# A change to a kernel

A Trainium2 kernel in raw Bass. Each change is traced through the code before it is run; then its result is given, and at the end why.

## The inputs

The reference program's inputs, by name, type and shape:

~~~text
x: float32 [128, 32, 128]
ctx_1024: float32 [128, 257, 128]
fside_BxS2_0: float32 [128, 257]
itok_BxS2_0_99: int32 [128, 257]
mask_1x1xSxS2_fk1: float32 [1, 1, 32, 257]
L0_xattn_Wq: float32 [128, 128]
L0_xattn_bq: float32 [128]
L0_xattn_Wk: float32 [128, 128]
L0_xattn_bk: float32 [128]
L0_xattn_Wv: float32 [128, 128]
L0_xattn_bv: float32 [128]
L0_xattn_Wo: float32 [128, 128]
L0_xattn_bo: float32 [128]
L0_attn_time_decay: float32 [128]
L0_attn_time_first: float32 [128]
L0_attn_key_w: float32 [128, 128]
L0_attn_value_w: float32 [128, 128]
L0_attn_recep_w: float32 [128, 128]
L0_attn_out_w: float32 [128, 128]
L0_ffn_gate_w: float32 [128, 24]
L0_ffn_gate_b: float32 [24]
L0_ffn_w1: float32 [24, 128, 512]
L0_ffn_b1: float32 [24, 512]
L0_ffn_w2: float32 [24, 512, 128]
L0_ffn_b2: float32 [24, 128]
L1_xattn_wq_w: float32 [128, 128]
L1_xattn_wq_b: float32 [128]
L1_xattn_wk_w: float32 [128, 128]
L1_xattn_wk_b: float32 [128]
L1_xattn_wv_w: float32 [128, 128]
L1_xattn_wv_b: float32 [128]
L1_xattn_dense_w: float32 [128, 128]
L1_xattn_dense_b: float32 [128]
L1_attn_Wq: float32 [128, 512]
L1_attn_Wkv: float32 [128, 1024]
L1_attn_Wo: float32 [512, 128]
L1_attn_bo: float32 [128]
L1_attn_rel_emb: float32 [32, 8]
L1_ffn_W_exp: float32 [128, 512]
L1_ffn_b_exp: float32 [512]
L1_ffn_up_weights: float32 [9, 256, 2, 2]
L1_ffn_up_bias: float32 [512]
L1_ffn_down_weights: float32 [9, 256, 2, 2]
L1_ffn_W_con: float32 [512, 128]
L1_ffn_b_con: float32 [128]
L1_ffn_down_bias: float32 [128]
L2_xattn_wq: float32 [128, 128]
L2_xattn_bq: float32 [128]
L2_xattn_wk: float32 [128, 128]
L2_xattn_bk: float32 [128]
L2_xattn_wv: float32 [128, 128]
L2_xattn_bv: float32 [128]
L2_xattn_wo: float32 [128, 128]
L2_xattn_bo: float32 [128]
L2_attn_segment_pos: int32 [8, 512]
L2_attn_a_param: float32 [128]
L2_attn_ig_w: float32 [8, 16, 16]
L2_attn_ig_b: float32 [8, 16]
L2_attn_ag_w: float32 [8, 16, 16]
L2_attn_ag_b: float32 [8, 16]
L2_ffn_Wr: float32 [128, 8]
L2_ffn_W1: float32 [8, 128, 512]
L2_ffn_b1: float32 [8, 512]
L2_ffn_W2: float32 [8, 512, 128]
L2_ffn_b2: float32 [8, 128]
L2_ffn_fw1: float32 [128, 512]
L2_ffn_fb1: float32 [512]
L2_ffn_fw2: float32 [512, 128]
L2_ffn_fb2: float32 [128]
L3_xattn_Wq: float32 [128, 128]
L3_xattn_Wk: float32 [128, 128]
L3_xattn_Wv: float32 [128, 128]
L3_xattn_Wo: float32 [128, 128]
L3_xattn_bo: float32 [128]
L3_attn_in_proj_w: float32 [384, 128]
L3_attn_in_proj_b: float32 [384]
L3_attn_out_proj_w: float32 [128, 128]
L3_attn_out_proj_b: float32 [128]
L3_ffn_gate_w: float32 [8, 128]
L3_ffn_expert_w1: float32 [8, 128, 256]
L3_ffn_expert_w2: float32 [8, 256, 128]
L3_ffn_ln_gamma: float32 [128]
L3_ffn_ln_beta: float32 [128]
~~~

## The kernel

This version passes the check below. Parts that the changes do not touch are left out, as marked.

~~~python
from contextlib import ExitStack
import concourse.bass as bass
from concourse import mybir
F32 = mybir.dt.float32
I32 = mybir.dt.int32
ACT = mybir.ActivationFunctionType
ALU = mybir.AluOpType
AX = mybir.AxisListType
P = 128
NB = 128
S = 32
KEYS = 257
# ... lines 13 to 16 left out
GROUPS = TILES // GT
# ... lines 18 to 44 left out
SIGNALS = ["dve_passed", "pe_passed", "act_passed", "dve_step", "act_step", "pool_step",
           "var_ready", "rstd_ready", "stat_ready", "xn_ready", "xd_ready", "xnT_psum", "xnT_ready",
           "proj_psum0", "proj_psum1", "proj_psum2", "proj_done0", "proj_done1", "proj_done2",
           "q_built", "v_turned", "v_built", "scores", "centred", "exp_ready", "sums_ready", "probs_ready", "pT_ready",
           "av_psum", "heads_ready", "y_psum", "x_added",
           "kv_psum", "k_psum", "k_ready", "v_ready", "s_summed", "exp_done", "pT_psum", "a_ready",
           "o_ready", "pb_ready", "pl_psum", "pl_ready", "pT2_psum", "pT2_ready",
# ... lines 52 to 55 left out
        self.sem, self.base, self.unit = sem, base, unit
# ... lines 57 to 100 left out
def program(nc, T, out):
    with ExitStack() as ctx:
# ... lines 103 to 105 left out
        B = [ctx.enter_context(nc.psum_tensor(f"bank{i}", [P, 512], F32)) for i in range(8)]
        X = sb("X", [P, TILES, P])
# ... lines 108 to 136 left out
        with ExitStack() as c1, nc.Block() as block:
# ... lines 138 to 142 left out
            def _(sp):
                sp.dma_start(V[:], T["vecs"]).then_inc(vecs_loaded.sem, 16)
                for dst, src in ((X, xt), (C, T["consts"])):
# ... lines 146 to 165 left out
            def _(dve):
# ... lines 167 to 193 left out
                st_.link(dve.tensor_copy(decay[:, :, 1:S], ex[:, 2, 0:S - 1].unsqueeze(1).to_broadcast([P, 16, S - 1])))
# ... lines 195 to 201 left out
        def norm(add_back=False, XN=None, fetch=None, jobs=(), gates=()):
            with ExitStack() as c2:
# ... lines 204 to 234 left out
                def _(dve):
                    st_ = Steps(dve, sig, "dve_step")
                    st_.count(dve.memset(nhalf[:], -0.5))
                    for h in range(2):
                        hs = slice(h * HT, (h + 1) * HT)
                        for t in range(h * HT, (h + 1) * HT):
                            st_.count(dve.bn_stats(st[:, t:t + 1, :], X[:, t:t + 1, :]))
# ... lines 242 to 256 left out
                    for k in range(GROUPS):
                        if NA + k < GROUPS:
                            for j in range(GT):
                                t = (NA + k) * GT + j
                                ins = dve.tensor_scalar(xn[:, t, :], X[:, t, :], mean[:, t:t + 1], rstd[:, t:t + 1],
# ... lines 262 to 271 left out
                    if add_back:
                        for g in range(GROUPS):
                            wait_normed(dve, g)
                            xg = X[:, g * GT:(g + 1) * GT, :]
# ... lines 276 to 278 left out
                def _(act):
                    for k in range(GROUPS + 3):
                        if k < NA:
                            act.wait_ge(*stat_ready(1 if k < GROUPS // 2 else 2))
                            for t in range(k * GT, (k + 1) * GT):
                                ins = act.activation(xn[:, t, :], X[:, t, :], ACT.Identity, bias=nmr[:, t:t + 1], scale=rstd[:, t:t + 1])
# ... lines 285 to 313 left out
        def project(jobs):
            psum = [sig(f"proj_psum{j}", 8) for j in range(len(jobs))]
            done = [sig(f"proj_done{j}", 8) for j in range(len(jobs))]
            with nc.Block() as block:
                @block.tensor
                def _(pe):
                    with pe.Fori(0, GROUPS // 2) as i:
                        for q in range(2):
                            g = i * 2 + q
                            for j, (dst, wt, src, bias, scale) in enumerate(jobs):
                                pe.wait_ge(*done[j](g - 1))
                                pe.matmul(B[2 * j + q][:], wt, src[:, bass.ds(g * GW, GW)],
                                          start=True, stop=True).then_inc(psum[j].sem, 1)
                @block.vector
                def _(dve):
                    with dve.Fori(0, GROUPS // 2) as i:
                        for q in range(2):
                            g = i * 2 + q
                            for j in (0, 2):
                                if j < len(jobs):
                                    dst, wt, src, bias, scale = jobs[j]
                                    dve.wait_ge(*psum[j](g + 1))
                                    dve.tensor_scalar(dst[:, bass.ds(g * GW, GW)], B[2 * j + q][:], bias, scale,
                                                      ALU.add, ALU.mult).then_inc(done[j].sem, 1)
                if len(jobs) > 1:
                    assert jobs[1][4] == 1.0
                    @block.scalar
                    def _(act):
                        with act.Fori(0, GROUPS // 2) as i:
                            for q in range(2):
                                g = i * 2 + q
                                act.wait_ge(*psum[1](g + 1))
                                act.activation(jobs[1][0][:, bass.ds(g * GW, GW)], B[2 + q][:], ACT.Identity,
                                               bias=jobs[1][3]).then_inc(done[1].sem, 1)
        def attn16(name, src, bv, bo, causal):
            with ExitStack() as c2:
# ... lines 350 to 368 left out
                pT_ready, av_psum = sig("pT_ready", 32), sig("av_psum", 32)
                heads_ready, y_psum, x_added = sig("heads_ready", 32), sig("y_psum", 32), sig("x_added", 32)
# ... lines 371 to 373 left out
                N = TILES
                def masked(eng, dst, srcap, mask):
                    return eng.tensor_tensor(dst, srcap.unsqueeze(2).to_broadcast([P, BPT, 4, S]),
                                             mask.unsqueeze(1).unsqueeze(3).to_broadcast([P, BPT, 4, S]), ALU.mult)
# ... lines 378 to 382 left out
                def _(pool):
                    def stages(t, q, ok):
                        pool.wait_ge(*scores(t - 1))
                        tok = bass.ds(t * P, P)
# ... lines 387 to 395 left out
                def _(pe):
                    def stages(t, q, ok):
# ... lines 398 to 411 left out
                        if ok(u):
                            pe.wait_ge(*pT_ready(u + 1))
# ... lines 414 to 421 left out
                        if ok(u):
                            pe.wait_ge(*heads_ready(u + 1))
                            pe.wait_ge(*x_added(u - 1))
# ... lines 425 to 428 left out
                            ins.then_inc(y_psum.sem, 1)
                    run(pe, stages, 2)
                @block.scalar
                def _(act):
                    def stages(t, q, ok):
# ... lines 434 to 437 left out
                        if ok(u):
# ... lines 439 to 441 left out
                            act.wait_ge(*y_psum(u - 1))
# ... lines 443 to 448 left out
                def _(dve):
# ... lines 450 to 456 left out
                    def turn(t, q):
                        dve.wait_ge(*v_built(t - 1))
                        dve.transpose(vt[:, q, :], VT[:, bass.ds(t * P, P)]).then_inc(v_turned.sem, 1)
                    def stages(t, q, ok):
                        if ok(t):
# ... lines 462 to 465 left out
                            st_.link(dve.tensor_reduce(mx[:, q, :], sv, AX.X, ALU.max))
                            dve.tensor_tensor(sv, sv, mx[:, q, :].unsqueeze(2).to_broadcast([P, 16, S]),
                                              ALU.subtract).then_inc(centred.sem, 1)
                        u, z = t - 3, 1 - q
                        if ok(u):
                            dve.wait_ge(*y_psum(u + 1))
                            xt_ = X[:, bass.ds(u, 1), :]
                            dve.tensor_tensor(xt_, xt_, B[4 + z][:, 0:P].unsqueeze(1), ALU.add).then_inc(x_added.sem, 1)
                        if ok(t + 1):
                            turn(t + 1, 1 - q)
                        if ok(t):
                            dve.wait_ge(*exp_ready(t + 1))
                            sv = SB[t % 4][:].rearrange("p (g k) -> p g k", k=S)
                            st_.link(dve.tensor_reduce(sm[:, q, :], sv, AX.X, ALU.add))
                            st_.link(dve.reciprocal(sm[:, q, :], sm[:, q, :]))
                            dve.tensor_tensor(e[:, q, :].rearrange("p (g k) -> p g k", k=S), sv,
                                              sm[:, q, :].unsqueeze(2).to_broadcast([P, 16, S]), ALU.mult).then_inc(e_normed.sem, 1)
                            dve.wait_ge(*e_normed(t + 1))
                            dve.wait_ge(*av_psum(t - 1))
                            dve.transpose(pt[:, q, :], e[:, q, :]).then_inc(pT_ready.sem, 1)
                    run(dve, stages, 3)
                    st_.close()
        def rwkv():
            with ExitStack() as c2:
# ... lines 490 to 497 left out
                y_psum, x_added = sig("y_psum", 8), sig("x_added", 8)
                block = c2.enter_context(nc.Block())
                def per_batch(ap, n):
                    return ap.unsqueeze(1).to_broadcast([P, 16, n])
                @block.vector
                def _(dve):
# ... lines 504 to 506 left out
                    for k in range(GROUPS + 1):
                        g, q = k, k % 2
                        if g < GROUPS:
# ... lines 510 to 514 left out
                            dve.wait_ge(*y_psum(g - 1))
# ... lines 516 to 520 left out
                        if g >= 0:
                            dve.wait_ge(*y_psum(g + 1))
                            xg = X[:, g * GT:(g + 1) * GT, :]
                            dve.tensor_tensor(xg, xg, B[g % 2][:].rearrange("p (t d) -> p t d", t=GT), ALU.add).then_inc(x_added.sem, 1)
                    st_.close()
                @block.tensor
                def _(pe):
                    for g in range(GROUPS):
                        q = g % 2
                        pe.wait_ge(*scan_ready(g + 1))
                        pe.wait_ge(*x_added(g - 1))
# ... lines 532 to 534 left out
                        ins.then_inc(y_psum.sem, 1)
        def rglru():
            with ExitStack() as c2:
# ... lines 538 to 547 left out
                scan_ready, y_psum, x_added = sig("scan_ready", 8), sig("y_psum", 8), sig("x_added", 8)
# ... lines 549 to 556 left out
                def _(act):
# ... lines 558 to 563 left out
                    for g in range(GROUPS):
# ... lines 565 to 567 left out
                        act.wait_ge(*y_psum(g - 1))
# ... lines 569 to 571 left out
                def _(dve):
# ... lines 573 to 581 left out
                    for k in range(GROUPS + 1):
# ... lines 583 to 594 left out
                        if g >= 0:
                            dve.wait_ge(*y_psum(g + 1))
                            xg = X[:, g * GT:(g + 1) * GT, :]
                            dve.tensor_tensor(xg, xg, B[g % 2][:].rearrange("p (t d) -> p t d", t=GT), ALU.add).then_inc(x_added.sem, 1)
                    st_.close()
                @block.tensor
                def _(pe):
                    for g in range(GROUPS):
                        q = g % 2
                        pe.wait_ge(*scan_ready(g + 1))
                        pe.wait_ge(*x_added(g - 1))
                        for j in range(GT):
                            ins = pe.transpose(B[q][:, j * P:(j + 1) * P], p[:, q, j * P:(j + 1) * P], ident)
                        ins.then_inc(y_psum.sem, 1)
        def gate_logits(G, E, gw, bias_row):
            with ExitStack() as c2:
# ... lines 611 to 624 left out
                def _(dve):
                    st_ = Steps(dve, sig, "dve_step")
                    for h in range(2):
# ... lines 628 to 632 left out
                        if bias_row is not None:
                            st_.count(dve.tensor_tensor(g, lg, bias[:].unsqueeze(1).to_broadcast([P, HT_, E]), ALU.add))
# ... lines 635 to 638 left out
        def bc(ap, E):
            return ap.unsqueeze(2).to_broadcast([P, TILES, E])
        def pick(st_, dve, G, m, hot, E, tmp):
            rev = const("rev")[:, 0:E].unsqueeze(1).to_broadcast([P, TILES, E])
            st_.link(dve.tensor_reduce(m[:], G, AX.X, ALU.max))
            st_.link(dve.tensor_tensor(hot, G, bc(m[:], E), ALU.is_equal))
            st_.link(dve.tensor_tensor(hot, hot, rev, ALU.mult))
            st_.link(dve.tensor_reduce(tmp[:], hot, AX.X, ALU.max))
            st_.link(dve.tensor_tensor(hot, hot, bc(tmp[:], E), ALU.is_equal))
        def route(kind, E, gw, bias_row, chosen):
            with ExitStack() as c2:
# ... lines 650 to 676 left out
                def _(dve):
# ... lines 678 to 691 left out
                    else:
                        st_.link(dve.tensor_reduce(m1[:], G[:], AX.X, ALU.max))
                        dve.tensor_tensor(G[:], G[:], bc(m1[:], E), ALU.subtract).then_inc(a_done.sem, 1)
                        dve.wait_ge(*b_done(1))
                        st_.link(dve.tensor_reduce(m1[:], G[:], AX.X, ALU.add))
# ... lines 697 to 704 left out
                    if kind == "capacity":
# ... lines 706 to 738 left out
                        st_.link(dve.tensor_reduce(g2[:], h2[:], AX.X, ALU.add))
                    st_.close()
        def experts(E, FC, Y, Cmb, w1, b1, w2, ready=None):
            with ExitStack() as c2:
# ... lines 743 to 754 left out
                down_psum, x_added = sig("down_psum", steps), sig("x_added", steps)
# ... lines 756 to 769 left out
                def _(sp):
                    def body(e, h, s, last):
                        sp.wait_ge(*down_psum(8 * (e - 1)))
                        sp.dma_start(W1[:, s, :], w1[bass.ds(e, 1)].rearrange("e p f -> p (e f)")).then_inc(w_loaded[s].sem, 16)
                        sp.dma_start(B1[:, s, :], b1[bass.ds(e, 1)].rearrange("e p c -> p (e c)")).then_inc(w_loaded[s].sem, 16)
                        sp.dma_start(W2[:, s], w2[bass.ds(e, 1)].rearrange("e (c p) n -> p (e c) n", p=P)).then_inc(w_loaded[s].sem, 16)
# ... lines 776 to 778 left out
                def _(pe):
                    def up(e, g, q, s):
                        for c in range(FC):
# ... lines 782 to 784 left out
                            pe.matmul(bank[:], W1[:, s, c * P:(c + 1) * P], XNT[:, bass.ds(g * GW, GW)],
                                      start=True, stop=True).then_inc(up_psum.sem, 1)
                    def down(e, g, q, s):
                        n = e * GROUPS + g
                        pe.wait_ge(*gelu_ready((n + 1) * FC))
                        pe.wait_ge(*x_added(n - 1))
# ... lines 791 to 826 left out
                def _(dve):
                    def body(e, h, s, last):
                        def fn(e, g, q):
                            n = e * GROUPS + g
                            dve.wait_ge(*down_psum(n + 1))
                            dve.wait_ge(*x_added(n - 7))
                            for j in range(GT):
                                t = g * GT + j
                                yt = Y[:, bass.ds(t, 1), :]
                                bj = B[4 + q][:, j * P:(j + 1) * P]
                                if Cmb is None:
                                    ins = dve.tensor_tensor(yt, bj.unsqueeze(1), yt, ALU.add)
                                else:
                                    ins = dve.scalar_tensor_tensor(
                                        out=yt, in0=bj.unsqueeze(1), scalar=Cmb[:, bass.ds(t, 1), bass.ds(e, 1)].rearrange("p a b -> p (a b)"),
                                        in1=yt, op0=ALU.mult, op1=ALU.add)
                            ins.then_inc(x_added.sem, 1)
                        over_groups(dve, e, fn)
                    over_experts(dve, body)
        def attn8():
            with ExitStack() as c2:
                def sb2(n, shape):
                    return hold(c2, n, shape)
                BPS, N = BPT, TILES
# ... lines 851 to 884 left out
                scores, centred, exp_ready, pT_ready = (sig(n, N) for n in ("scores", "centred", "exp_ready", "pT_ready"))
                s_summed = sig("s_summed", N)
                av_psum, o_ready, a_ready, y_psum, x_added = (sig(n, N) for n in ("av_psum", "o_ready", "a_ready", "y_psum", "x_added"))
# ... lines 888 to 897 left out
                def _(pe):
                    def stages(t, q, ok):
                        z = 1 - q
                        if ok(t):
                            tok = bass.ds(t * P, P)
# ... lines 903 to 906 left out
                            pe.wait_ge(*x_added(t - 1))
# ... lines 908 to 916 left out
                        if ok(u):
                            pe.wait_ge(*pT_ready(u + 1))
                            pe.wait_ge(*o_ready(u))
                            pe.wait_ge(*a_ready(u))
# ... lines 921 to 941 left out
                        if ok(u):
                            pe.wait_ge(*o_ready(u + 1))
                            pe.wait_ge(*a_ready(u + 1))
# ... lines 945 to 949 left out
                            ins.then_inc(y_psum.sem, 1)
                    run(pe, stages, 1)
                @block.scalar
                def _(act):
                    def stages(t, q, ok):
# ... lines 955 to 962 left out
                        if ok(u):
                            act.wait_ge(*av_psum(u + 1))
                            act.wait_ge(*y_psum(u - 1))
# ... lines 966 to 972 left out
                def _(dve):
                    st_ = Steps(dve, sig, "dve_step")
                    def stages(t, q, ok):
# ... lines 976 to 981 left out
                        if ok(u):
                            dve.wait_ge(*av_psum(u + 1))
                            dve.wait_ge(*y_psum(u - 1))
                            dve.tensor_copy(o[:, z, 2, :], B[6][:, 0:P])
                            dve.tensor_copy(o[:, z, 3, :], B[7][:, 0:P]).then_inc(a_ready.sem, 1)
                        if ok(t):
                            dve.wait_ge(*scores(t + 1))
                            ev = e[:, q].rearrange("p h (b k) -> p h b k", k=S)
                            for h in range(2):
                                ins = dve.tensor_tensor(ev[:, h], B[2 + h][:, 0:P].rearrange("p (b k) -> p b k", k=S),
                                                        bias[:, h, :].unsqueeze(1).to_broadcast([P, BPS, S]), ALU.add)
# ... lines 993 to 998 left out
                            st_.link(dve.tensor_reduce(m, eg, AX.X, ALU.max))
                            dve.tensor_tensor(eg, eg, m.unsqueeze(2).to_broadcast([P, 8, S]), ALU.subtract).then_inc(centred.sem, 1)
                        if ok(u):
                            dve.wait_ge(*y_psum(u + 1))
                            xt_ = X[:, bass.ds(u, 1), :]
                            dve.tensor_tensor(xt_, xt_, B[1][:, 0:P].unsqueeze(1), ALU.add).then_inc(x_added.sem, 1)
                        if ok(t):
                            dve.wait_ge(*exp_ready(t + 1))
                            st_.link(dve.tensor_reduce(m, eg, AX.X, ALU.add))
                            st_.link(dve.reciprocal(m, m))
                            st_.link(dve.tensor_tensor(eg, eg, m.unsqueeze(2).to_broadcast([P, 8, S]), ALU.mult))
                            dve.transpose(pt[:, q].rearrange("p h s -> p (h s)"), e[:, q].rearrange("p h s -> p (h s)"))\
                                .then_inc(pT_ready.sem, 1)
                    run(dve, stages, 1, st_, 10)
                    st_.close()
        def place(E, K, M, token_of, copy_of, expert_of, blocks):
            with ExitStack() as c2:
# ... lines 1016 to 1045 left out
                def _(dve):
# ... lines 1047 to 1064 left out
                    st_.link(dve.tensor_tensor(above[:], cum[:, :, TILES - 1:TILES].to_broadcast([P, E, 32]),
                                                const("multiples").unsqueeze(1).to_broadcast([P, E, 32]), ALU.is_gt))
                    st_.link(dve.tensor_tensor(cum[:], cum[:], tot[:], ALU.subtract))
                    st_.link(dve.tensor_reduce(nb[:], above[:], AX.X, ALU.add))
                    st_.link(dve.tensor_tensor_scan(end[:], const("ones")[:, 0:E], nb[:], 0.0, ALU.mult, ALU.add))
                    st_.link(dve.tensor_tensor(ended[:], end[0:1, :].unsqueeze(1).to_broadcast([1, blocks, E]),
                                                const("block_no")[0:1, 0:blocks].unsqueeze(2).to_broadcast([1, blocks, E]), ALU.is_le))
                    st_.link(dve.tensor_tensor(nb[:], end[:], nb[:], ALU.subtract))
                    st_.link(dve.tensor_reduce(at[:], ended[:], AX.X, ALU.add))
                    st_.link(dve.tensor_scalar(nb[:], nb[:], float(P), -1.0, ALU.mult, ALU.add))
                    st_.link(dve.tensor_scalar(at[:], at[:], float(E - 1), None, ALU.min))
                    st_.link(dve.tensor_tensor(cum[:], cum[:], nb[:].unsqueeze(2).to_broadcast([P, E, TILES]), ALU.add))
# ... lines 1077 to 1082 left out
                    for k in range(K):
                        st_.link(dve.tensor_tensor(A[:], M[k][:], pos[:], ALU.mult))
                        st_.link(dve.tensor_reduce(slot[:, k, :], A[:], AX.X, ALU.add))
                    if K == 2:
                        st_.link(dve.tensor_reduce(has[:], M[1][:], AX.X, ALU.add))
# ... lines 1088 to 1116 left out
        def sparse_experts(E, K, FC, w1, kept, W2, B1, b2s, w2_loaded, g, token_of, copy_of, expert_of, blocks, Y):
            with ExitStack() as c2:
# ... lines 1119 to 1121 left out
                N = blocks
                with ExitStack() as c3:
# ... lines 1124 to 1142 left out
                    def expert(eng, b):
                        return eng.value_load(expert_of[0:1, bass.ds(b, 1)], min_val=0, max_val=E - 1)
                    @block.gpsimd
                    def _(pool):
                        pool.wait_ge(*kept(8))
                        for x in range(N + 4):
                            if x < N:
                                if x >= 4:
                                    pool.wait_ge(*x_turned(x - 3))
                                pool.indirect_dma_start(xb[:, x % 4, :], None, T["token_rows"],
                                                        bass.IndirectOffsetOnAxis(ap=token_of[:, x:x + 1], axis=0))\
                                    .then_inc(gathered[x % 4].sem, 16)
                            b = x - 4
                            if b >= 0:
                                pool.wait_ge(*yb_ready(b + 1))
                                pool.indirect_dma_start(T["copy_outs"], bass.IndirectOffsetOnAxis(ap=copy_of[:, b:b + 1], axis=0),
# ... lines 1159 to 1162 left out
                    def _(sp):
                        expert_at = {}
                        def stages(x, r_, i, ok):
# ... lines 1166 to 1169 left out
                            if ok(x):
                                sp.wait_ge(*u_psum(x - 3))
                                sp.dma_start(W1[:, r_, :], w1[bass.ds(expert_at[r_], 1)].rearrange("e p f -> p (e f)"))\
# ... lines 1173 to 1175 left out
                    def _(pe):
                        pe.wait_ge(*w2_loaded)
                        second_of = {}
                        def stages(x, r_, i, ok):
# ... lines 1180 to 1199 left out
                            if ok(b):
# ... lines 1201 to 1204 left out
                                for c in range(FC):
                                    ins = pe.matmul(B[6 + q][:, 0:P], hT[:, q, c * P:(c + 1) * P],
                                                    W2[:, bass.ds(e, 1), c, :].rearrange("p e n -> p (e n)"),
# ... lines 1208 to 1211 left out
                    def _(act):
                        act.wait_ge(*w2_loaded)
                        def stages(x, r_, i, ok):
                            b, q = x - 1, (r_ - 1) % 2
                            if ok(b):
# ... lines 1217 to 1220 left out
                                for c in range(FC):
                                    ins = act.activation(hT[:, q, c * P:(c + 1) * P], B[2 + q][:, c * P:(c + 1) * P], ACT.Gelu,
                                                         bias=B1[:, bass.ds(e, 1), c])
# ... lines 1224 to 1226 left out
                    def _(dve):
                        dve.wait_ge(*w2_loaded)
                        def stages(x, r_, i, ok):
# ... lines 1230 to 1235 left out
                            if ok(b):
                                e = expert(dve, b) if b2s is not None else None
                                dve.wait_ge(*yb_psum(b + 1))
                                if not isinstance(b, int) or b >= 4:
# ... lines 1240 to 1242 left out
                                else:
                                    dve.sem_inc(sig.sems["dve_passed"], 1)
                                    dve.tensor_tensor(yb[:, j, :], B[6 + q][:, 0:P], b2s[:, bass.ds(e, 1), :].rearrange("p e n -> p (e n)"),
# ... lines 1246 to 1250 left out
                x_added = sig("x_added", GROUPS)
# ... lines 1252 to 1254 left out
                def _(sp):
                    for gr in range(GROUPS):
                        if gr >= RING:
                            sp.wait_ge(*x_added(gr - RING + 1))
# ... lines 1259 to 1261 left out
                def _(dve):
                    st_ = Steps(dve, sig, "dve_step")
                    for gr in range(GROUPS):
                        dve.wait_ge(*back[gr % RING](K * (gr // RING + 1)))
                        for k in range(K):
                            for j in range(GT):
# ... lines 1268 to 1270 left out
                                else:
                                    ins = dve.scalar_tensor_tensor(out=X[:, t, :], in0=yg[:, gr % RING, k, j, :], scalar=g[k][:, t:t + 1],
                                                                   in1=X[:, t, :], op0=ALU.mult, op1=ALU.add)
                                if k == K - 1 and j == GT - 1:
                                    ins.then_inc(x_added.sem, 1)
# ... lines 1276 to 1280 left out
        def moe(kind, E, K, FC, blocks, gw, bias_row, w1, b1, w2, b2, add_back, Y=None):
            with ExitStack() as c0:
# ... lines 1283 to 1291 left out
                def fetch(sp):
# ... lines 1293 to 1296 left out
                    if b2 is not None:
                        sp.dma_start(b2s[:].rearrange("p e n -> p (e n)"),
                                     b2.rearrange("e n -> (e n)").unsqueeze(0).to_broadcast([P, E * P])).then_inc(w2_loaded.sem, 16)
# ... lines 1300 to 1339 left out
        def xattn(name):
            bias = name != "x3"
            with ExitStack() as c2:
# ... lines 1343 to 1351 left out
                vs = sb2("vs", [P, 8, 2 * P])
# ... lines 1353 to 1361 left out
                N = NB
# ... lines 1363 to 1367 left out
                pT_psum, pT_ready, pT2_psum, pT2_ready = (sig(n, N) for n in ("pT_psum", "pT_ready", "pT2_psum", "pT2_ready"))
                pb_ready = sig("pb_ready", N)
                pl_psum, pl_ready = sig("pl_psum", TILES), sig("pl_ready", TILES)
                av_psum, a_ready, o_ready = (sig(n, N) for n in ("av_psum", "a_ready", "o_ready"))
                y_psum, x_added = sig("y_psum", TILES), sig("x_added", TILES)
                row_loaded = sig("row_loaded", 4 if name == "x1" else 0)
                last_loaded, last_psum, last_ready = sig("w_loaded", 1), sig("a_done", 1), sig("b_done", 1)
                DEPTH = 7
                U = 8
                block = c2.enter_context(nc.Block())
                def run(eng, stages, steps=None, per=0):
                    for x in range(U):
                        stages(x, x, 0, lambda b: 0 <= b < N)
                    with (steps.loop(1, N // U, per) if steps else eng.Fori(1, N // U)) as i:
                        for r_ in range(U):
                            stages(i * U + r_, r_, i, lambda b: True)
                    for x in range(N, N + DEPTH):
                        stages(x, x % U, x // U, lambda b: 0 <= b < N)
                @block.sync
                def _(sp):
                    sp.dma_start(clast[:], T["ctx_last"]).then_inc(last_loaded.sem, 16)
                    if name == "x1":
                        for A in range(4):
                            sp.dma_start(maskq[32 * A:32 * A + 32, :], T["mask"]).then_inc(row_loaded.sem, 16)
                    def load(x, b, j):
                        sp.wait_ge(*kv_psum(b - 3))
                        sp.dma_start(ct[j][:], T["ctxT"].rearrange("p (b k) -> p b k", k=KEYS)[:, bass.ds(b, 1), :]
                                     .rearrange("p b k -> p (b k)")).then_inc(loads[j].sem, 16)
                        if rows is not None:
                            sp.wait_ge(*s_summed(4 * (b - 3)))
                            sp.dma_start(rows[j][:], T["rows_" + name][bass.ds(b, 1), :].to_broadcast([P, KEYS]))\
                                .then_inc(loads[j].sem, 16)
                        if keep is not None:
                            sp.wait_ge(*k_ready(b - 3))
                            sp.dma_start(keep[j][:], T["rows_keep"][bass.ds(b, 1), :].to_broadcast([P, KEYS]))\
                                .then_inc(loads[j].sem, 16)
                    for x in range(8):
                        load(x, x, x % 4)
                    with sp.Fori(1, N // U) as i:
                        for r_ in range(U):
                            load(0, i * U + r_, r_ % 4)
                @block.gpsimd
                def _(pool):
                    def stages(x, r_, i, ok):
                        b, q = x, r_ % 2
                        if ok(b):
                            pool.wait_ge(*scores(4 * (b - 1)))
                            pool.tensor_tensor(qb[:, q], QT[:, bass.ds(b * S, S)].unsqueeze(1).to_broadcast([P, 4, S]),
                                               const("head").unsqueeze(2).to_broadcast([P, 4, S]), ALU.mult)\
                                .then_inc(q_built.sem, 1)
                        b, j, tq = x - 3, (r_ - 3) % 4, (r_ - 3) % 8 // 4
                        if ok(b):
                            pool.wait_ge(*p_ready(b + 1))
                            if j == 0:
                                pool.wait_ge(*pl_psum((b // 4 if isinstance(b, int) else i * (U // 4) + (r_ - 3) // 4) - 1))
                            pool.tensor_tensor(PB[:, tq, :, j, :], sx[:, j, :, KEYS - 1:KEYS].to_broadcast([P, 4, S]),
                                               const("eye32").unsqueeze(1).to_broadcast([P, 4, S]), ALU.mult)\
                                .then_inc(pb_ready.sem, 1)
                        b, j = x - 2, (r_ - 2) % 4
                        if ok(b):
                            pool.wait_ge(*rs_ready(b + 1))
                            pool.tensor_tensor(sx[:, j, :, 0:KEYS], sx[:, j, :, 0:KEYS], rs[:, j, :].unsqueeze(2).to_broadcast([P, 4, KEYS]),
                                               ALU.mult).then_inc(p_ready.sem, 1)
                    run(pool, stages)
                @block.tensor
                def _(pe):
                    pe.wait_ge(*last_loaded(1))
                    pe.matmul(B[7][:, 0:NB], w(name + "_v"), clast[:], start=True, stop=True)
                    pe.matmul(B[7][:, P:2 * P], ones_row, r(name + "_bo"), start=True, stop=True).then_inc(last_psum.sem, 1)
                    pe.wait_ge(*last_ready(1))
                    def stages(x, r_, i, ok):
                        b, q, j = x - 4, r_ % 2, (r_ - 4) % 4
# ... lines 1440 to 1449 stand in the diff
                                ins = pe.transpose(B[7][:, h * P:(h + 1) * P], sx[:, j, h, P:2 * P], ident)
                            ins.then_inc(pT2_psum.sem, 1)
                        b, j = x, r_ % 4
                        if ok(b):
                            pe.wait_ge(*loads[j](per_load * (i * (U // 4) + r_ // 4 + 1)))
                            pe.wait_ge(*k_ready(b))
                            pe.matmul(B[4][:, 0:KEYS], w(name + "_k"), ct[j][:], start=True, stop=True).then_inc(k_psum.sem, 1)
                            pe.wait_ge(*v_ready(b))
                            for c in range(2):
                                ins = pe.matmul(B[5][:, c * P:(c + 1) * P], ct[j][:, c * P:(c + 1) * P], w(name + "_v"),
                                                start=True, stop=True)
                            ins.then_inc(kv_psum.sem, 1)
                        b, q, j = x - 4, r_ % 2, (r_ - 4) % 4
                        if ok(b):
                            pe.wait_ge(*pT2_ready(b + 1))
                        if r_ % 4 == 2 and ok(x - 10):
                            pe.wait_ge(*pl_ready((x - 10) // 4 + 1 if isinstance(x, int) else i * (U // 4) + (r_ - 10) // 4 + 1))
                            if not ok(b):
                                pe.wait_ge(*pT2_ready(N))
                            pe.matmul(B[7][:, P:2 * P], oT[:], w(name + "_o"), start=True, stop=True).then_inc(y_psum.sem, 1)
                        if r_ % 4 == 1 and ok(x - 9):
                            tl, tq = (x - 9) // 4 if isinstance(x, int) else i * (U // 4) + (r_ - 9) // 4, (r_ - 9) % 8 // 4
                            pe.wait_ge(*pb_ready(4 * (tl + 1)))
# ... lines 1473 to 1490 stand in the diff
                        b, q = x - 1, (r_ - 1) % 2
                        if ok(b):
                            pe.wait_ge(*k_ready(b + 1))
                            pe.wait_ge(*q_built(b + 1))
                            pe.wait_ge(*s_summed(4 * b))
                            for h in range(4):
                                p = slice(32 * h, 32 * h + 32)
                                pe.matmul(B[h][:, 0:KEYS], qb[p, q].rearrange("p j s -> p (j s)"), kT[p, q, :],
                                          start=True, stop=True, tile_position=(32 * h, 0)).then_inc(scores.sem, 1)
                    run(pe, stages)
                @block.scalar
                def _(act):
                    def stages(x, r_, i, ok):
                        def exps(b, hs, j):
                            for h in hs:
                                act.wait_ge(*s_summed(4 * b + h + 1))
                                ins = act.activation(sx[:, j, h, 0:KEYS], sx[:, j, h, 0:KEYS], ACT.Exp, bias=nm[:, j, h:h + 1], scale=-1.0,
                                                     accum_out=sm[:, j, h:h + 1])
                            return ins
                        if ok(x - 2):
                            exps(x - 2, (0,), (r_ - 2) % 4)
                        b, q = x - 4, r_ % 2
                        if ok(b):
                            act.wait_ge(*pT2_psum(b + 1))
                            act.wait_ge(*av_psum(b - 1))
                            act.copy(pt[:, q, 1, :], B[7][:]).then_inc(pT2_ready.sem, 1)
                        if ok(x - 2):
                            exps(x - 2, (1, 2, 3), (r_ - 2) % 4).then_inc(exp_done.sem, 1)
                        b, q = x, r_ % 2
                        if ok(b):
                            if keep is None:
                                act.wait_ge(*k_psum(b + 1))
                                act.wait_ge(*scores(4 * (b - 1)))
                                act.activation(kT[:, q, :], B[4][:, 0:KEYS], ACT.Identity, bias=v(name + "_bk")).then_inc(k_ready.sem, 1)
                            else:
                                act.wait_ge(*kv_psum(b + 1))
                                act.wait_ge(*av_psum(b - 7))
                                act.copy(vs[:, r_, :], B[5][:, 0:2 * P]).then_inc(v_ready.sem, 1)
                    run(act, stages)
                @block.vector
                def _(dve):
                    st_ = Steps(dve, sig, "dve_step")
                    dve.wait_ge(*last_psum(1))
                    st_.count(dve.tensor_copy(VL[:], B[7][:, 0:NB]))
                    st_.link(dve.tensor_copy(bor[:], B[7][:, P:2 * P]))
                    st_.link(dve.tensor_tensor(X[:], X[:], bor[:].unsqueeze(1).to_broadcast([P, TILES, P]), ALU.add))
                    dve.sem_inc(last_ready.sem, 1)
                    if name == "x1":
                        dve.wait_ge(*row_loaded(4))
                        st_.link(dve.tensor_scalar(maskq[:], maskq[:], -1.0e9, None, ALU.mult))
                    def stages(x, r_, i, ok):
                        def reduce(b, j, hs):
                            add = maskq[:] if rows is None else rows[j][:]
                            for h in hs:
                                dve.wait_ge(*scores(4 * b + h + 1))
                                dve.sem_inc(sig.sems["dve_passed"], 1)
                                dve.tensor_tensor_reduce(sx[:, j, h, 0:KEYS], B[h][:, 0:KEYS], add, -1.0, 3.0e38, ALU.add, ALU.min,
                                                         nm[:, j, h:h + 1]).then_inc(s_summed.sem, 1)
                        b, j = x - 3, (r_ - 3) % 4
                        if ok(b):
                            dve.wait_ge(*exp_done(b + 1))
                            dve.wait_ge(*p_ready(b - 3))
                            dve.reciprocal(rs[:, j, :], sm[:, j, :]).then_inc(rs_ready.sem, 1)
                        b, j = x - 2, (r_ - 2) % 4
                        if ok(b):
                            dve.wait_ge(*pT2_psum(b - 3))
                            dve.wait_ge(*pb_ready(b - 3))
                            reduce(b, j, (0, 1))
                        b, q = x - 4, r_ % 2
                        if ok(b):
                            dve.wait_ge(*pT_psum(b + 1))
                            dve.wait_ge(*av_psum(b - 1))
                            dve.tensor_copy(pt[:, q, 0, :], B[6][:]).then_inc(pT_ready.sem, 1)
                        if ok(x - 2):
                            reduce(x - 2, (r_ - 2) % 4, (2, 3))
                        b, q, j = x, r_ % 2, r_ % 4
                        if ok(b):
                            if keep is not None:
                                dve.wait_ge(*k_psum(b + 1))
                                dve.wait_ge(*scores(4 * (b - 1)))
                                dve.tensor_tensor(kT[:, q, :], B[4][:, 0:KEYS], keep[j][:], ALU.mult).then_inc(k_ready.sem, 1)
                            else:
# ... lines 1573 to 1586 stand in the diff
                        b, q = x - 5, (r_ - 5) % 2
# ... lines 1588 to 1597 stand in the diff
                            dve.wait_ge(*o_ready(4 * (tl + 1)))
                            for k in range(4):
                                to = oT[:, k * S:(k + 1) * S]
                                ins = dve.scalar_tensor_tensor(out=to, in0=B[7][:, k * S:(k + 1) * S], scalar=VL[:, bass.ds(tl * 4 + k, 1)],
                                                               in1=to, op0=ALU.mult, op1=ALU.add)
                            ins.then_inc(pl_ready.sem, 1)
                    run(dve, stages)
                    st_.close()
        def butterfly_ffn():
            H2 = 512
            with ExitStack() as c2:
                def sb2(n, shape):
                    return hold(c2, n, shape)
                W1, W2, B1 = sb2("W1", [P, 1, H2]), sb2("W2", [P, 1, 4, P]), sb2("B1", [P, 1, 4])
                with ExitStack() as c3:
                    wu, wd = (hold(c3, n, [P, 9, 2 * H2]) for n in ("wu", "wd"))
                    wb = hold(c3, "wb", [32, 9, 2 * S])
                    U, D = hold(c3, "U", [P, H2]), hold(c3, "D", [P, H2])
                    ub, ubt = hold(c3, "ub", [32, 2, S]), hold(c3, "ubt", [P, 4])
                    ready_early, row_loaded = sig("w_loaded0", 4), sig("w_loaded1", 2)
                    def fetch(sp):
                        sp.dma_start(wb[:], T["up_wb"]).then_inc(row_loaded.sem, 16)
                        sp.dma_start(ub[:, 0, :], T["b_exp"]).then_inc(row_loaded.sem, 16)
                        sp.dma_start(wu[:], T["up_w"].rearrange("s n -> (s n)").unsqueeze(0).to_broadcast([P, 9 * 2 * H2])
                                     .rearrange("p (s n) -> p s n", s=9)).then_inc(ready_early.sem, 16)
                        sp.dma_start(wd[:], T["down_w"].rearrange("s n -> (s n)").unsqueeze(0).to_broadcast([P, 9 * 2 * H2])
                                     .rearrange("p (s n) -> p s n", s=9)).then_inc(ready_early.sem, 16)
                        sp.dma_start(U[:], T["W_exp"]).then_inc(ready_early.sem, 16)
                        sp.dma_start(D[:], T["W_conT"]).then_inc(ready_early.sem, 16)
                    norm(fetch=fetch)
                    tu, td_ = (hold(c3, n, [P, 2 * H2]) for n in ("tu", "td"))
                    tb = hold(c3, "tb", [32, 2 * S])
                    both = hold(c3, "both", [P, P])
                    spread = sig("w_loaded", 4)
                    b_done, c_done, d_done = (sig(n, 1) for n in ("b_done", "c_done", "d_done"))
                    block = c3.enter_context(nc.Block())
                    @block.sync
                    def _(sp):
                        sp.wait_ge(*b_done(1))
                        for k in range(4):
                            sp.dma_start(ubt[k * S:(k + 1) * S, :], ub[:, 0, 4 * k:4 * k + 4]).then_inc(spread.sem, 16)
                    def product(dve, out, vec, wt, o):
                        half = wt.free_size() // 2
                        return dve.tensor_tensor(out[:, o * half:(o + 1) * half], vec, wt[:, o * half:(o + 1) * half], ALU.mult)
                    def pair_sum(dve, vec, prod, st):
                        pr = prod.rearrange("p (o n i t) -> p n o i t", o=2, i=2, t=st)
                        return dve.tensor_tensor(vec.rearrange("p (n o t) -> p n o t", o=2, t=st),
                                                 pr[:, :, :, 0, :], pr[:, :, :, 1, :], ALU.add)
                    @block.vector
                    def _(dve):
                        st_ = Steps(dve, sig, "dve_step")
                        dve.wait_ge(*row_loaded(2))
                        st_.link(dve.memset(ub[:, 1, :], 0.0))
                        for s in range(5):
                            for o in range(2):
                                st_.count(product(dve, tb[0:16, :], ub[0:16, 0, :], wb[0:16, s, :], o))
                            st_.wait()
                            st_.link(pair_sum(dve, ub[0:16, 0, :], tb[0:16, :], 1 << s))
                        st_.link(dve.transpose(ub[:, 1, :], ub[:, 0, :]))
                        for s in range(5, 9):
                            st = 1 << (s - 5)
                            for o in range(2):
                                st_.count(product(dve, tb[:, 0:S], ub[:, 1, 0:16], wb[:, s, 0:S], o))
                            st_.wait()
                            ins = pair_sum(dve, ub[:, 1, 0:16], tb[:, 0:S], st)
# ... lines 1663 to 1666 left out
                        for s in range(9):
                            up_st, down_st = 1 << s, 1 << (8 - s)
                            for o in range(2):
                                st_.count(product(dve, tu[:], U[:], wu[:, s, :], o))
                                st_.count(product(dve, td_[:], D[:], wd[:, 8 - s, :], o))
                            st_.wait()
                            st_.count(pair_sum(dve, U[:], tu[:], up_st))
# ... lines 1674 to 1676 left out
                        st_.count(dve.tensor_copy(W1[:, 0, :], U[:]))
# ... lines 1678 to 1682 left out
                        st_.link(dve.tensor_tensor(X[:], X[:], both[:].unsqueeze(1).to_broadcast([P, TILES, P]), ALU.add))
# ... lines 1684 to 1692 left out
                experts(1, 4, X, None, None, None, None, ready=(W1, W2, B1))
        def norm_affine_add(Y):
            with ExitStack() as c2:
# ... lines 1696 to 1701 left out
                x_added, stored = sig("x_added", 8), sig("stored", 8)
# ... lines 1703 to 1715 left out
                def _(dve):
                    st_ = Steps(dve, sig, "dve_step")
                    with st_.loop(0, GROUPS, GT) as g:
                        for j in range(GT):
                            st_.count(dve.bn_stats(st[:, bass.ds(g * GT + j, 1), :], Y[:, bass.ds(g * GT + j, 1), :]))
# ... lines 1721 to 1732 left out
                    with st_.loop(0, GROUPS // 2, 12) as i:
                        for q in range(2):
                            g = i * 2 + q
                            for j in range(GT):
                                t = g * GT + j
                                st_.count(dve.tensor_scalar(yn[:, q, j, :], Y[:, bass.ds(t, 1), :], mean[:, bass.ds(t, 1)],
                                                            rstd[:, bass.ds(t, 1)], ALU.subtract, ALU.mult))
                            st_.wait()
                            st_.link(dve.tensor_tensor(yn[:, q], yn[:, q], gb[:, 0, :].unsqueeze(1).to_broadcast([P, GT, P]), ALU.mult))
                            st_.link(dve.tensor_tensor(yn[:, q], yn[:, q], gb[:, 1, :].unsqueeze(1).to_broadcast([P, GT, P]), ALU.add))
                            xg = X[:, bass.ds(g * GT, GT), :]
                            dve.tensor_tensor(xg, xg, yn[:, q], ALU.add).then_inc(x_added.sem, 1)
                    st_.close()
                @block.sync
                def _(sp):
                    with sp.Fori(0, GROUPS) as g:
                        sp.wait_ge(*x_added(g + 1))
                        sp.dma_start(ot[:, bass.ds(g * GT, GT), :], X[:, bass.ds(g * GT, GT), :]).then_inc(stored.sem, 16)
# ... lines 1751 to 1776 left out
def layout(inputs):
# ... lines 1778 to 1809 left out
    vs = {"x0_bq": a["L0_xattn_bq"], "x0_bk": a["L0_xattn_bk"], "x0_bv": a["L0_xattn_bv"],
# ... lines 1811 to 1816 left out
    for c in range(4):
        vs[f"up_b{c}"] = a["L1_ffn_up_bias"][c * P:(c + 1) * P]
    out["vecs"] = np.ascontiguousarray(np.stack([vs[n] for n in VECS], axis=1))
# ... lines 1820 to 1890 left out
~~~

## The check

Each version is built for the chip and then run in the instruction-level simulator with its race detector on. The run must end, and the outputs must be finite and agree with the reference within bounds. A version can fail by a data race, a semaphore race, a deadlock, NaN or inf, wrong values, a read of memory that it has not written, or a refusal by the build. The simulator fills memory that was never written with NaN and refuses most reads of bytes that still belong to an earlier tile. The race detector takes semaphore waits and drains, with what follows from them, as order. Queue order serves between TensorE's matmuls and transposes, except in the row-tile case below; on another engine it does not order a compute instruction's write after an earlier compute instruction's read, whatever the distance. It also counts as data races, when nothing orders them, two engines on one PSUM bank and 32-partition quadrant, reads included; two matmuls from different row tiles of one tiling mode into one bank and quadrant; and two Pool instructions in which different Q7 cores both read or both write the same 16 partitions, the cores being counted from each operand's start partition. A wait on an engine's compute instruction covers its earlier compute instructions. Most reads of SBUF or PSUM bytes last written under another tensor's name are refused, padding included.

## Change 1, to the kernel above

~~~diff
--- before.py
+++ after.py
@@ -1440,10 +1440,10 @@
                         if ok(b):
                             pe.wait_ge(*p_ready(b + 1))
                             pe.wait_ge(*pT_ready(b))
-                            pe.wait_ge(*a_ready(b - 1))
                             for h in range(4):
                                 ins = pe.transpose(B[6][:, h * P:(h + 1) * P], sx[:, j, h, 0:P], ident)
                             ins.then_inc(pT_psum.sem, 1)
+                            pe.wait_ge(*a_ready(b - 1))
                             pe.wait_ge(*pl_ready((x - 6) // 4 if isinstance(x, int) else i * (U // 4) + (r_ - 6) // 4))
                             pe.wait_ge(*x_added((x - 7) // 4 if isinstance(x, int) else i * (U // 4) + (r_ - 7) // 4))
                             for h in range(4):
@@ -1473,18 +1473,19 @@
                             if not ok(b):
                                 pe.wait_ge(*pT2_ready(N))
                                 pe.wait_ge(*x_added(tl))
+                                pe.wait_ge(*a_ready(N))
                             for g in range(4):
                                 ins = pe.matmul(B[7][32 * g:32 * g + 32, 0:P], const("of_head"), PB[:, tq, g].rearrange("p b s -> p (b s)"),
                                                 start=True, stop=True, tile_position=(0, 32 * g), skip_group_check=True)
                             ins.then_inc(pl_psum.sem, 1)
                         b, q, j8 = x - 5, (r_ - 5) % 2, (r_ - 5) % 8
                         if ok(b):
-                            pe.wait_ge(*pT_ready(b + 2 if not isinstance(b, int) else min(b + 2, N)))
-                            pe.wait_ge(*pT2_ready(b + 1))
+                            pe.wait_ge(*pT_ready(b + 1))
+                            pe.wait_ge(*pT2_ready(b + 2 if not isinstance(b, int) else min(b + 2, N)))
                             pe.wait_ge(*a_ready(b))
                             for c in range(2):
                                 for h in range(4):
-                                    ins = pe.matmul(B[6][32 * h:32 * h + 32, 0:P], vs[:, j8, c * P + 32 * h:c * P + 32 * h + 32],
+                                    ins = pe.matmul(B[7][32 * h:32 * h + 32, 2 * P:3 * P], vs[:, j8, c * P + 32 * h:c * P + 32 * h + 32],
                                                     pt[:, q, c, h * P:(h + 1) * P], start=(c == 0), stop=(c == 1),
                                                     tile_position=(0, 32 * h), skip_group_check=True)
                             ins.then_inc(av_psum.sem, 1)
@@ -1573,14 +1574,11 @@
                                 dve.wait_ge(*kv_psum(b + 1))
                                 dve.wait_ge(*av_psum(b - 7))
                                 dve.tensor_copy(vs[:, r_, :], B[5][:, 0:2 * P]).then_inc(v_ready.sem, 1)
-                        if r_ % 4 == 2 and ok(x - 10):
-                            t = (x - 10) // 4 if isinstance(x, int) else i * (U // 4) + (r_ - 10) // 4
-                            dve.wait_ge(*y_psum(t + 1))
-                            xt_ = X[:, bass.ds(t, 1), :]
-                            dve.tensor_tensor(xt_, xt_, B[7][:, P:2 * P].unsqueeze(1), ALU.add).then_inc(x_added.sem, 1)
                         b, q = x - 6, (r_ - 6) % 2
                         if ok(b):
                             dve.wait_ge(*a_ready(b + 1))
+                            if (r_ - 6) % 4 == 0:
+                                dve.wait_ge(*y_psum(b // 4 if isinstance(b, int) else i * (U // 4) + (r_ - 6) // 4))
                             dve.tensor_reduce(oT[:, ((r_ - 6) % 4) * S:((r_ - 6) % 4) * S + S],
                                               a[:, q].rearrange("p (j s) -> p s j", j=4), AX.X, ALU.add)\
                                 .then_inc(o_ready.sem, 1)
@@ -1588,10 +1586,15 @@
                         if ok(b):
                             dve.wait_ge(*av_psum(b + 1))
                             dve.scalar_tensor_tensor(out=a[:, q].rearrange("p (j s) -> p j s", j=4),
-                                                     in0=B[6][:, 0:P].rearrange("p (j s) -> p j s", j=4),
+                                                     in0=B[7][:, 2 * P:3 * P].rearrange("p (j s) -> p j s", j=4),
                                                      scalar=v(name + "_bv" if bias else "zero"),
                                                      in1=const("head").unsqueeze(2).to_broadcast([P, 4, S]),
                                                      op0=ALU.add, op1=ALU.mult).then_inc(a_ready.sem, 1)
+                        if r_ % 4 == 2 and ok(x - 10):
+                            t = (x - 10) // 4 if isinstance(x, int) else i * (U // 4) + (r_ - 10) // 4
+                            dve.wait_ge(*y_psum(t + 1))
+                            xt_ = X[:, bass.ds(t, 1), :]
+                            dve.tensor_tensor(xt_, xt_, B[7][:, P:2 * P].unsqueeze(1), ALU.add).then_inc(x_added.sem, 1)
                         if r_ % 4 == 1 and ok(x - 9):
                             tl = (x - 9) // 4 if isinstance(x, int) else i * (U // 4) + (r_ - 9) // 4
                             dve.wait_ge(*pl_psum(tl + 1))
~~~

### Trace

1. The hunks, in order.
 - PE section A: `a_ready(b - 1)` moves from before the B[6] transposes to before the B[7] ones.
 - PE `pl` matmul: the tail branch gains `a_ready(N)`.
 - PE av matmuls: output goes from B[6][0:P] to B[7][2P:3P]. The waits become `pT_ready(b + 1)` and `pT2_ready(b + 2)`, capped at N.
 - DVE: the X add leaves its place before the `oT` reduce, which gains a `y_psum(b // 4)` wait when (r_-6)%4 is 0.
 - DVE: `a` now reads B[7][2P:3P], and the X add follows it.

2. Does B[6] lose protection? Its writers are now only the transposes, and its one printed reader in the loop is `tensor_copy(pt[:, q, 0, :], B[6][:])`. At x=12 (b=8), `pT_ready(8)` means the copy of b=7 has ended. The av result is no longer there, so `a_ready` is not needed. `sx` is covered by `p_ready(9)`.

3. B[7] in a middle trip, x=12. The transposes of b=8 fill all 512 columns after `a_ready(7)`, which is `a` of b=6 and would be one short if av of b=7 came earlier. Av of b=7 is issued at x=12 itself, in section D. The last av before A is b=6, from x=11, and its reader is a_ready number 7. The count fits.

4. ACT reads B[7] and incs `pT2_ready` to 9. Section C waits `pT2_ready(9)`, and av b=7 waits it again as b+2. So av begins after ACT's read. DVE reads after `av_psum(8)`, and step 13 opens B[7] only at `a_ready(8)`. PE, ACT and DVE therefore take turns on the bank.

5. Can DVE read `pl` while PE writes av in the same bank? At x=9, PE issues `pl` for tl=0, then av of b=4. DVE reaches `pl_psum(1)` only after `a` has waited `av_psum(5)`, so av is done. PE next touches B[7] at x=10 after `pl_ready((10-6)//4)` = `pl_ready(1)`.

6. The same question for y. At x=10 PE writes B[7][P:2P] after `pl_ready(1)`, then av of b=5. The X add now stands after `av_psum(6)`; in its old place it would have met av in the bank. At x=11 the transposes wait `x_added((11-7)//4)` = 1. In the loop, r_=3 gives 2i-1, which equals (8i+3-7)/4.

7. Accumulation bits: the Trainium skill says in its PSUM page that a starting matmul clears bits, not data, over bank and written quadrants. The av group runs c=0 for four quadrants, then c=1, with no other matmul between. The finished y and `pl` data keep their bytes. The tiles are column tiles with row 0, and TensorE order serves between them.

8. Does `oT` lose its guard with the X add moved? Tile 1's first reduce is b=4 at x=10, which waits `y_psum(1)`. In the loop r_=2 gives 2i-1 and r_=6 gives 2i, matching b/4. Later columns follow that wait on DVE. `pl` at x=13 also comes after it.

9. Could that new wait deadlock? `y_psum(1)` is issued in PE section C of x=10. It needs `pl_ready(1)` (DVE x=9), `pT2_ready(7)` (ACT x=10) and k/v waits from x=9. ACT needs `s_summed` for head 0 of b=8, from `reduce(b, j, (0, 1))`, earlier in DVE's step. PE's section A waits `a_ready(5)`, from DVE x=9. No arrow returns to the waiting reduce.

10. `a` and `pt` reuse. `a[:, q]` of b was read by the reduce of b-2 one step earlier, before `a` of b-1. PE waits `a_ready(b)` before av, and DVE waits `av_psum(b + 1)`; that orders the write after the read. `pt` slots keep `av_psum(b - 1)` on both writers, and av reads them after `pT_ready(b + 1)` and `pT2_ready`.

11. Tail, N=128. At x=132 A is skipped; av b=127 waits `pT2_ready(128)` and `a_ready(127)`. Step 131 already waited `x_added(31)`, and step 130 waited `pl_ready(31)`. At x=133 `pl` of tl=31 waits `x_added(31)` and the new `a_ready(128)`, so DVE's last read precedes it. At x=134 y waits `pl_ready(32)`; no av follows, and DVE reads at `y_psum(32)`.

12. Operands: `scalar_tensor_tensor` has one PSUM tensor input; columns 256 to 383 lie in the bank, and av starts at partition 32h as its tile says. These are legal.

13. Weighing: no fault was found. The riskiest access is the av write into B[7] near the X add's read. It is closed by the add standing after `dve.wait_ge(*av_psum(b + 1))` and by PE's `x_added` wait. The forecast is a pass.

Verdict before the run: it passes the check (chance of passing: 90 in 100).

### Result

The version passed the check. It also gave the right result on a Trainium2 chip.

## Why change 1 passed

A near version failed with a data race:

~~~text
PsumBankConflict: PSUM bank conflict (core 0): DVE READ(bank7) and the earlier PE WRITE(bank7) both use PSUM bank 7, partitions 0-31, and nothing orders them: the earlier instruction is PE instruction #4642 and engine DVE is only synchronized with PE instructions through #4641.
Prior Instruction I-7803 :  PE Matmult wait:S[x_added]>=95 out=[dt.float32@bank7_set:[[512, 32], [1, 128]]] in=[dt.float32@PB_1_set+512:[[1024, 128], [1, 128]], dt.float32@C_set+480:[[704, 128], [1, 32]]] start_tensor_calc=True stop_tensor_calc=True tile_size=(128, 32) tile_position=(0, 0) 
[cut]
~~~

From that version to this one:

~~~diff
--- before.py
+++ after.py
@@ -1474,4 +1474,5 @@
                                 pe.wait_ge(*pT2_ready(N))
                                 pe.wait_ge(*x_added(tl))
+                                pe.wait_ge(*a_ready(N))
                             for g in range(4):
                                 ins = pe.matmul(B[7][32 * g:32 * g + 32, 0:P], const("of_head"), PB[:, tq, g].rearrange("p b s -> p (b s)"),
~~~

It could most easily have broken at the drained end. In a middle trip, the B[7] transposes wait `a_ready(b - 1)` before PE writes the bank again. At x=132 and x=133, `b = x - 4` is 128 and 129, so that section is skipped. The last av (b=127) is issued at x=132, and DVE reads its result as `in0=B[7][:, 2 * P:3 * P]` after `av_psum(128)`. At x=133 PE writes `pl` for tl=31 into B[7][0:P]. Only `pe.wait_ge(*a_ready(N))` holds that write until the DVE read has ended.

The near version lacks exactly this line. Its message names a PE matmul into bank 7, columns 0 to 127, from `PB_1` at `tile_position=(0, 0)`: the tail `pl` matmul with tq=(5-9)%8//4=1. The wait `S[x_added]>=95` fits `x_added(31)` on a base of 64. The DVE instruction is not named; it is likely the b=127 read, since DVE is synchronized through #4641, likely the last av matmul, and the write is #4642.

Disjoint columns do not help. The check's rule, and the PSUM page of the Trainium skill, go by bank and 32-partition quadrant; the page makes such an overlap `PSUM_COLLISION`. The near version on a chip: not run.

The trace in hindsight. The forecast was right. 

Step 11 decided it: at x=133 it takes `x_added(31)` and the new `a_ready(128)`, so the read of the b=127 av result precedes the `pl` write. The near version's race lies exactly there. Step 13 ranked the X add as riskiest; that access is closed as stated, by its place after `av_psum(b + 1)` and PE's `x_added` wait.

The pass settles, for this check, the doubts about a cycle through the new `y_psum` wait (step 9) and about the reuse of `oT` and `a` (steps 8 and 10). The chip's right result agrees with step 7 on the accumulation bits.

To carry over. When a pipelined result moves into a PSUM bank that other stages write, check the drain trips where the steady-state guard is skipped by its `ok(b)`: each remaining write to that bank and quadrant needs a wait for the last reader, even at other columns.
